# Cross-trip semaphore handshakes rebuilt around initial credits issued by the GpSimd engine

A Trainium2 kernel in raw Bass, reviewed for correctness before it was run.

## The reference

~~~python
import numpy as np
import jax
import jax.numpy as jnp
def _softmax(x, axis=-1):
    return jax.nn.softmax(x, axis=axis)
def _gelu(x):
    return jax.nn.gelu(x, approximate=True)
def _silu(x):
    return jax.nn.silu(x)
def _sigmoid(x):
    return jax.nn.sigmoid(x)
def _layernorm(x, axis=-1, eps=1e-05):
    m = jnp.mean(x, axis=axis, keepdims=True)
    v = jnp.var(x, axis=axis, keepdims=True)
    return (x - m) / jnp.sqrt(v + eps)
def _scatter_add(tgt, idx, src, axis=0):
    return tgt.at[idx].add(src)
def _segment_sum(src, seg, n):
    return jax.ops.segment_sum(src, seg, n)
kernel_name = 'mk_adj_resnorm_d4_adj_r2_cc016d'
def setup_inputs(seed: int=0):
    np.random.seed(seed)
    _w = jnp.asarray
    def _rec_inputs():
        import jax
        import jax.numpy as jnp
        _gk = jax.random.key(seed)
        x = 7.34e-05 + 1 * jax.random.normal(jax.random.fold_in(_gk, 1), (64, 128, 256), jnp.float32)
        _a = jax.random.bernoulli(jax.random.fold_in(_gk, 2), 0.015625, (128, 128))
        _a = jnp.logical_or(_a, jnp.swapaxes(_a, -1, -2))
        _a = jnp.logical_or(_a, jnp.eye(128, dtype=bool))
        _af = _a.astype(jnp.float32)
        adj = _af
        return (x, adj)
    x, adj = _rec_inputs()
    def _L0_gnn_setup():
        import jax, jax.numpy as jnp
        import numpy as np
        B, N, D, H = (16, 1025, 256, 8)
        LN_EPS = 1e-05
        def _make_mask(key, n):
            n_proto = n - 1
            adj = jax.random.bernoulli(key, 0.03, (n_proto, n_proto)).astype(jnp.float32)
            adj = jnp.clip(adj + adj.T + jnp.eye(n_proto, dtype=jnp.float32), 0.0, 1.0)
            mask = jnp.zeros((n, n), dtype=jnp.float32)
            mask = mask.at[0, :].set(1.0).at[:, 0].set(1.0)
            mask = mask.at[1:, 1:].set(adj)
            return mask
        key = jax.random.key(seed)
        ks = jax.random.split(key, 7)
        s = 1.0 / np.sqrt(D)
        return {'x': jax.random.normal(ks[0], (B, N, D), dtype=jnp.float32), 'w_qkv': jax.random.uniform(ks[1], (D, 3 * D), dtype=jnp.float32, minval=-s, maxval=s), 'w_proj': jax.random.uniform(ks[2], (D, D), dtype=jnp.float32, minval=-s, maxval=s), 'b_proj': jnp.zeros((D,), dtype=jnp.float32), 'ln_gamma': jnp.ones((D,), dtype=jnp.float32), 'ln_beta': jnp.zeros((D,), dtype=jnp.float32), 'attn_mask': _make_mask(ks[3], N)}
    _L0_gnn_all = _L0_gnn_setup()
    _L0_gnn_in = {k: v for k, v in _L0_gnn_all.items() if k in ('w_qkv', 'w_proj', 'b_proj', 'ln_gamma', 'ln_beta')}
    del _L0_gnn_all
    def _L1_gnn_setup():
        import jax, jax.numpy as jnp
        import numpy as np
        B, N, D, T = (64, 128, 256, 3)
        def _lin(v, W, b):
            return jnp.einsum('...i,oi->...o', v, W) + b
        key = jax.random.key(seed)
        ks = jax.random.split(key, 12)
        s2 = 1.0 / np.sqrt(2 * D)
        s1 = 1.0 / np.sqrt(D)
        return {'x': jax.random.normal(ks[0], (B, N, D), jnp.float32), 'in_mat': jax.random.uniform(ks[1], (N, N), jnp.float32) / N, 'out_mat': jax.random.uniform(ks[2], (N, N), jnp.float32) / N, 'w3_w': jax.random.normal(ks[3], (D, 2 * D), jnp.float32) * s2, 'w3_b': jnp.zeros((D,), jnp.float32), 'u3_w': jax.random.normal(ks[4], (D, D), jnp.float32) * s1, 'u3_b': jnp.zeros((D,), jnp.float32), 'w4_w': jax.random.normal(ks[5], (D, 2 * D), jnp.float32) * s2, 'w4_b': jnp.zeros((D,), jnp.float32), 'w5_w': jax.random.normal(ks[6], (D, 2 * D), jnp.float32) * s2, 'w5_b': jnp.zeros((D,), jnp.float32), 'u5_w': jax.random.normal(ks[7], (D, D), jnp.float32) * s1, 'u5_b': jnp.zeros((D,), jnp.float32)}
    _L1_gnn_all = _L1_gnn_setup()
    _L1_gnn_in = {k: v for k, v in _L1_gnn_all.items() if k in ('w3_w', 'w3_b', 'u3_w', 'u3_b', 'w4_w', 'w4_b', 'w5_w', 'w5_b', 'u5_w', 'u5_b')}
    del _L1_gnn_all
    def _L2_gnn_setup():
        import jax, jax.numpy as jnp
        import numpy as np
        ALPHA = 0.2
        key = jax.random.key(seed)
        k0, k1, k2, k3 = jax.random.split(key, 4)
        B, N, C, F = (64, 512, 256, 256)
        x = jax.random.normal(k0, (B, N, C), dtype=jnp.float32)
        W = jax.random.normal(k1, (C, F), dtype=jnp.float32) * (1.414 / np.sqrt(C + F))
        a = jax.random.normal(k2, (2 * F, 1), dtype=jnp.float32) * (1.414 / np.sqrt(2 * F + 1))
        beta = jnp.ones((1,), dtype=jnp.float32)
        mask = (jax.random.uniform(k3, (N, N)) < 0.3).astype(jnp.float32)
        return {'x': x, 'W': W, 'a': a, 'beta': beta, 'mask': mask}
    _L2_gnn_all = _L2_gnn_setup()
    _L2_gnn_in = {k: v for k, v in _L2_gnn_all.items() if k in ('W', 'a', 'beta')}
    del _L2_gnn_all
    def _L3_gnn_setup():
        import jax, jax.numpy as jnp
        import numpy as np
        B, N, D = (8, 1024, 256)
        key = jax.random.key(seed)
        k1, k2, k3, k4, k5 = jax.random.split(key, 5)
        neuron_states = jax.random.normal(k1, (B, N, D), dtype=jnp.float32)
        adjacency = jax.random.randint(k2, (N, N), 0, 2).astype(jnp.float32)
        scale = 1.0 / np.sqrt(D)
        Wq = jax.random.normal(k3, (D, D), dtype=jnp.float32) * scale
        Wk = jax.random.normal(k4, (D, D), dtype=jnp.float32) * scale
        Wv = jax.random.normal(k5, (D, D), dtype=jnp.float32) * scale
        return {'neuron_states': neuron_states, 'adjacency': adjacency, 'Wq': Wq, 'Wk': Wk, 'Wv': Wv}
    _L3_gnn_all = _L3_gnn_setup()
    _L3_gnn_in = {k: v for k, v in _L3_gnn_all.items() if k in ('Wq', 'Wk', 'Wv')}
    del _L3_gnn_all
    return {'x': x, 'adj': adj, 'L0_gnn_w_qkv': _L0_gnn_in['w_qkv'], 'L0_gnn_w_proj': _L0_gnn_in['w_proj'], 'L0_gnn_b_proj': _L0_gnn_in['b_proj'], 'L0_gnn_ln_gamma': _L0_gnn_in['ln_gamma'], 'L0_gnn_ln_beta': _L0_gnn_in['ln_beta'], 'L1_gnn_w3_w': _L1_gnn_in['w3_w'], 'L1_gnn_w3_b': _L1_gnn_in['w3_b'], 'L1_gnn_u3_w': _L1_gnn_in['u3_w'], 'L1_gnn_u3_b': _L1_gnn_in['u3_b'], 'L1_gnn_w4_w': _L1_gnn_in['w4_w'], 'L1_gnn_w4_b': _L1_gnn_in['w4_b'], 'L1_gnn_w5_w': _L1_gnn_in['w5_w'], 'L1_gnn_w5_b': _L1_gnn_in['w5_b'], 'L1_gnn_u5_w': _L1_gnn_in['u5_w'], 'L1_gnn_u5_b': _L1_gnn_in['u5_b'], 'L2_gnn_W': _L2_gnn_in['W'], 'L2_gnn_a': _L2_gnn_in['a'], 'L2_gnn_beta': _L2_gnn_in['beta'], 'L3_gnn_Wq': _L3_gnn_in['Wq'], 'L3_gnn_Wk': _L3_gnn_in['Wk'], 'L3_gnn_Wv': _L3_gnn_in['Wv']}
def reference(x, adj, L0_gnn_w_qkv, L0_gnn_w_proj, L0_gnn_b_proj, L0_gnn_ln_gamma, L0_gnn_ln_beta, L1_gnn_w3_w, L1_gnn_w3_b, L1_gnn_u3_w, L1_gnn_u3_b, L1_gnn_w4_w, L1_gnn_w4_b, L1_gnn_w5_w, L1_gnn_w5_b, L1_gnn_u5_w, L1_gnn_u5_b, L2_gnn_W, L2_gnn_a, L2_gnn_beta, L3_gnn_Wq, L3_gnn_Wk, L3_gnn_Wv):
    import jax
    import jax.numpy as jnp
    def _L0_gnn_ref(x, w_qkv, w_proj, b_proj, ln_gamma, ln_beta, attn_mask):
        import jax, jax.numpy as jnp
        import numpy as np
        B, N, D, H = (16, 1025, 256, 8)
        LN_EPS = 1e-05
        def _make_mask(key, n):
            n_proto = n - 1
            adj = jax.random.bernoulli(key, 0.03, (n_proto, n_proto)).astype(jnp.float32)
            adj = jnp.clip(adj + adj.T + jnp.eye(n_proto, dtype=jnp.float32), 0.0, 1.0)
            mask = jnp.zeros((n, n), dtype=jnp.float32)
            mask = mask.at[0, :].set(1.0).at[:, 0].set(1.0)
            mask = mask.at[1:, 1:].set(adj)
            return mask
        b, n, d = x.shape
        hd = d // H
        scale = hd ** (-0.5)
        qkv = (x @ w_qkv).reshape(b, n, 3, H, hd).transpose(2, 0, 3, 1, 4)
        q, k, v = (qkv[0], qkv[1], qkv[2])
        attn = jnp.einsum('bhnd,bhmd->bhnm', q, k) * scale
        attn = jnp.where(attn_mask[None, None] == 0, -jnp.inf, attn)
        attn = jax.nn.softmax(attn, axis=-1)
        o = jnp.einsum('bhnm,bhmd->bhnd', attn, v).transpose(0, 2, 1, 3).reshape(b, n, d)
        o = o @ w_proj + b_proj
        mu = jnp.mean(o, axis=-1, keepdims=True)
        var = jnp.mean(jnp.square(o - mu), axis=-1, keepdims=True)
        ln = (o - mu) * jax.lax.rsqrt(var + LN_EPS) * ln_gamma + ln_beta
        return o + ln
    def _L1_gnn_ref(x, in_mat, out_mat, w3_w, w3_b, u3_w, u3_b, w4_w, w4_b, w5_w, w5_b, u5_w, u5_b):
        import jax, jax.numpy as jnp
        import numpy as np
        B, N, D, T = (64, 128, 256, 3)
        def _lin(v, W, b):
            return jnp.einsum('...i,oi->...o', v, W) + b
        h = x
        for _ in range(T):
            a_in = jnp.einsum('nm,bmd->bnd', in_mat, h)
            a_out = jnp.einsum('nm,bmd->bnd', out_mat, h)
            av = jnp.concatenate([a_in, a_out], axis=-1)
            z = jax.nn.sigmoid(_lin(av, w3_w, w3_b) + _lin(h, u3_w, u3_b))
            r = jax.nn.sigmoid(_lin(av, w4_w, w4_b) + _lin(h, u3_w, u3_b))
            hv = jnp.tanh(_lin(av, w5_w, w5_b) + _lin(r * h, u5_w, u5_b))
            h = (1.0 - z) * h + z * hv
        return h
    def _L2_gnn_ref(x, W, a, beta, mask):
        import jax, jax.numpy as jnp
        import numpy as np
        ALPHA = 0.2
        F_ = W.shape[1]
        h = jnp.einsum('bnc,cf->bnf', x, W)
        a1, a2 = (a[:F_, 0], a[F_:, 0])
        s1 = jnp.einsum('bnf,f->bn', h, a1)
        s2 = jnp.einsum('bnf,f->bn', h, a2)
        e = jax.nn.leaky_relu(s1[:, :, None] + s2[:, None, :], negative_slope=ALPHA)
        e = e * mask[None, :, :]
        att = jax.nn.softmax(e, axis=2)
        h_prime = jnp.einsum('bij,bjf->bif', att, h)
        return jax.nn.elu(h_prime + beta * h)
    def _L3_gnn_ref(neuron_states, adjacency, Wq, Wk, Wv):
        import jax, jax.numpy as jnp
        import numpy as np
        B, N, D = (8, 1024, 256)
        q = jnp.einsum('bnd,ed->bne', neuron_states, Wq)
        k = jnp.einsum('bnd,ed->bne', neuron_states, Wk)
        v = jnp.einsum('bnd,ed->bne', neuron_states, Wv)
        rel = jnp.einsum('bnd,bmd->bnm', q, k)
        rel = adjacency.T[None, :, :] * rel
        rel = rel / jnp.linalg.norm(rel, axis=2, keepdims=True)
        return jnp.einsum('bnm,bmd->bnd', rel, v)
    x = _layernorm(x + _L0_gnn_ref(x, L0_gnn_w_qkv, L0_gnn_w_proj, L0_gnn_b_proj, L0_gnn_ln_gamma, L0_gnn_ln_beta, adj), axis=-1)
    x = _layernorm(x + _L1_gnn_ref(x, adj, adj, L1_gnn_w3_w, L1_gnn_w3_b, L1_gnn_u3_w, L1_gnn_u3_b, L1_gnn_w4_w, L1_gnn_w4_b, L1_gnn_w5_w, L1_gnn_w5_b, L1_gnn_u5_w, L1_gnn_u5_b), axis=-1)
    x = _layernorm(x + _L2_gnn_ref(x, L2_gnn_W, L2_gnn_a, L2_gnn_beta, adj), axis=-1)
    x = _layernorm(x + _L3_gnn_ref(x, adj, L3_gnn_Wq, L3_gnn_Wk, L3_gnn_Wv), axis=-1)
    return x
_drawn_inputs = setup_inputs
def setup_inputs(seed=0):
    import zlib
    import numpy as np
    out = dict(_drawn_inputs(seed))
    spreads = {'L0_gnn_b_proj': (0.0, 0.1),
     'L0_gnn_ln_gamma': (1.0, 0.2),
     'L0_gnn_ln_beta': (0.0, 0.1),
     'L1_gnn_w3_b': (0.0, 0.1),
     'L1_gnn_u3_b': (0.0, 0.1),
     'L1_gnn_w4_b': (0.0, 0.8),
     'L1_gnn_w5_b': (0.0, 0.1),
     'L1_gnn_u5_b': (0.0, 0.1)}
    factors = {}
    for name, (base, spread) in spreads.items():
        noise = np.random.default_rng([zlib.crc32(name.encode()), seed]).standard_normal(out[name].shape)
        drawn = base * np.exp(spread * noise) if base else spread * noise
        out[name] = jnp.asarray(drawn.astype(out[name].dtype))
    for name, factor in factors.items():
        out[name] = (out[name] * factor).astype(out[name].dtype)
    return out
~~~

## The kernel before

This version passed the check below.

Parts that the change does not touch are left out, as marked.

~~~python
from contextlib import ExitStack
import concourse.bass as bass
from concourse import mybir
F32 = mybir.dt.float32
F32R = mybir.dt.float32r
F16 = mybir.dt.float16
ALU = mybir.AluOpType
ACT = mybir.ActivationFunctionType
AX_X = mybir.AxisListType.X
P = 128
HEADS = 8
LN_EPS = 1e-5
ALPHA = 0.2
STEPS = 3
GR = 4
GROUPS = (0, 1)
FAR = -30000.0
W3, W4, W5, U3, U5, WM, WV = range(7)
class Signal:
    def __init__(self, ctx, nc, name, per_trip):
        self.sems = [ctx.enter_context(nc.semaphore(f"{name}_{g}")) for g in GROUPS]
        self.per_trip = per_trip
    def __getitem__(self, g):
        return self.sems[g]
    def at(self, trip, k):
        return trip * self.per_trip + k
def gnn_stack_kernel(nc, x, adj, w_qkv, w_proj, b_proj, ln_gamma, ln_beta, w3_w, w3_b, u3_w, u3_b, w4_w, w4_b,
                     w5_w, w5_b, u5_w, u5_b, gat_w, gat_a, gat_beta, wq, wk, wv, out):
    B, N, D = x.shape
    HD = D // HEADS
    SCALE = float(HD) ** -0.5
    KC = D // P
    TRIPS = B // (GR * len(GROUPS))
    COLS = GR * N
    HW = HD + 1
    assert N == P and COLS == 512 and KC == 2 and B % (GR * len(GROUPS)) == 0
    with ExitStack() as ctx:
        def sb(name, shape, dt):
            return ctx.enter_context(nc.sbuf_tensor(name, shape, dt))
        def sem(name):
            return ctx.enter_context(nc.semaphore(name))
        def sig(name, per_trip):
            return Signal(ctx, nc, name, per_trip)
        def per_group(name, shape, dt):
            return [sb(f"{name}_{g}", shape, dt) for g in GROUPS]
        ps = ctx.enter_context(nc.psum_tensor("ps", [P, 8, 512], F32))
        def bank(g, b):
            return ps[:, 4 * g + b, :]
        def banks(g, b, n):
            return ps[:, 4 * g + b:4 * g + b + n, :]
        ident = sb("ident", [P, P], F32)
        ident16 = sb("ident16", [P, P], F16)
        ones = sb("ones", [P, 2], F32)
        gate_cell = sb("gate_cell", [P, 1], F32)
        neg_half = sb("neg_half", [P, GR], F32)
        adj_sb = sb("adj_sb", [P, N], F32)
        adjT16 = sb("adjT16", [P, N], F16)
        far_id = sb("far_id", [P, P], F16)
        far16 = sb("far16", [P, 2, N], F16)
        qkv_hi = sb("qkv_hi", [P, KC, 3 * D], F32R)
        qkv_lo = sb("qkv_lo", [P, KC, 3 * D], F32R)
        proj_hi = sb("proj_hi", [P, KC, D], F32R)
        proj_lo = sb("proj_lo", [P, KC, D], F32R)
        wt_hi = sb("wt_hi", [P, 6, KC, D], F32R)
        wt_lo = sb("wt_lo", [P, 6, KC, D], F32R)
        gat_hi = sb("gat_hi", [P, KC, D + 2], F32R)
        gat_lo = sb("gat_lo", [P, KC, D + 2], F32R)
        wa2_hi = sb("wa2_hi", [P, KC, P], F32R)
        wa2_lo = sb("wa2_lo", [P, KC, P], F32R)
        beta_col = sb("beta_col", [P, 1], F32)
        bproj_row = sb("bproj_row", [P, D], F32)
        gamma_row = sb("gamma_row", [P, D], F32)
        lnbeta_row = sb("lnbeta_row", [P, D], F32)
        bias_raw = sb("bias_raw", [P, 5, KC], F32)
        bias_sum = sb("bias_sum", [P, 3, KC], F32)
        bias_act = sb("bias_act", [P, 3, KC], F32)
        x_in = per_group("x_in", [P, GR, D], F32)
        fT_hi = per_group("fT_hi", [P, KC, COLS], F32R)
        fT_lo = per_group("fT_lo", [P, KC, COLS], F32R)
        q_hi = per_group("q_hi", [P, KC, COLS], F16)
        q_lo = per_group("q_lo", [P, KC, COLS], F16)
        v_hi = per_group("v_hi", [P, GR, HEADS, HW], F16)
        v_lo = per_group("v_lo", [P, GR, HEADS, HW], F16)
        row_max = per_group("row_max", [P, HEADS], F32)
        neg_max = per_group("neg_max", [P, HEADS], F32)
        inv_sum = per_group("inv_sum", [P, HEADS], F32)
# ... lines 87 to 108 left out
        mov_lo = per_group("mov_lo", [P, KC, 2, 4, P], F32R)
        def rows_of(t, first=0, size=GR * D):
            return t[:, :, :].rearrange("p a b -> p (a b)")[:, first:first + size]
        def as_rows(t):
            return rows_of(t).rearrange("p (i d) -> p i d", d=D)
        prob = [rows_of(t).rearrange("p (s n) -> p s n", n=N) for t in tz]
        out_sb = [as_rows(t) for t in tz]
        temp = [as_rows(t) for t in hT]
        temp2 = [as_rows(t) for t in tr]
        k_hi, k_lo = ([t[:, 2 * n:2 * n + 2, :].bitcast(F16) for t in resid] for n in range(2))
        pT_hi, pT_lo = ([t[:, n, :].bitcast(F16).rearrange("p (s m) -> p s m", m=N) for t in rh] for n in range(2))
        h16_hi = [as_rows(t) for t in q_hi]
        h16_lo = [as_rows(t) for t in q_lo]
        g_hi = [as_rows(t) for t in aT_hi]
        g_lo = [as_rows(t) for t in aT_lo]
        edge = [t[:, 0, :].rearrange("p (i n) -> p i n", n=N) for t in rh]
        edge2 = [t[:, 1, :].rearrange("p (i n) -> p i n", n=N) for t in rh]
        eT_hi = [t[:, 0, :].rearrange("p (i n) -> p i n", n=N) for t in rh_hi]
        eT_lo = [t[:, 0, :].rearrange("p (i n) -> p i n", n=N) for t in rh_lo]
        pair_raw = [tz[0], tz[1], rh[0]]
        square_raw = [rows_of(t, n, KC * D).rearrange("p (c d) -> p c d", c=KC)
                      for t in (rh[1], hT[0], hT[1]) for n in (0, KC * D)]
        proj_raw = square_raw[5]
        summed = [rows_of(t, n, KC * D).rearrange("p (c d) -> p c d", c=KC)
                  for t in (tr[0], tr[1]) for n in (0, KC * D)]
        qkv_raw = [rows_of(t, 0, 3 * D) for t in feat]
        wv_hi, wv_lo = (rows_of(t[0], 0, KC * D).rearrange("p (c d) -> p c d", c=KC) for t in (aT_hi, aT_lo))
        a_row = rows_of(resid[0], 0, 2 * D)
        a_junk = rows_of(resid[0], 2 * D, D)
        gat_raw = rows_of(resid[1], 0, KC * (D + 2)).rearrange("p (c d) -> p c d", c=KC)
        ld_weights = sem("ld_weights")
        ident_made = sem("ident_made")
        prep_v = sem("prep_v")
        prep_pe = sem("prep_pe")
        prep_done = sem("prep_done")
        stored = sem("stored")
        x_loaded = sig("x_loaded", 16)
        t_ps = sig("t_ps", 2 * 5)
        t_hi = sig("t_hi", 2 * 5)
        t_lo = sig("t_lo", 2 * 5)
        qkv_ps, qkv_hid, qkv_lod = sig("qkv_ps", 6), sig("qkv_hid", 6), sig("qkv_lod", 6)
        score_ps = sig("score_ps", GR)
        max_step = sig("max_step", 2 * GR)
        prob_done = sig("prob_done", GR)
        pT_ps = sig("pT_ps", 2 * GR)
        pT_hid, pT_lod = sig("pT_hid", 2 * GR), sig("pT_lod", 2 * GR)
        pv_ps = sig("pv_ps", GR)
        o_step = sig("o_step", 2 * GR)
        proj_ps = sig("proj_ps", 2)
        proj_done = sig("proj_done", 2)
        xo_done = sig("xo_done", 1)
        xob_done = sig("xob_done", 1)
        scaled_done = sig("scaled_done", 1)
        resid_done = sig("resid_done", 4)
        moment = sig("moment", 3 * 5)
        rstd_done = sig("rstd_done", 5)
        nmr_done = sig("nmr_done", 5)
        norm_done = sig("norm_done", 5)
        hT_done = sig("hT_done", 2)
        h16_hid = sig("h16_hid", 1 + 2 * (STEPS - 1))
        h16_lod = sig("h16_lod", 1 + 2 * (STEPS - 1))
        a_ps, a_hid, a_lod = sig("a_ps", 2 * STEPS), sig("a_hid", 2 * STEPS), sig("a_lod", 2 * STEPS)
        z_ps, z_done = sig("z_ps", 2 * STEPS), sig("z_done", 2 * STEPS)
        r_ps, r_done = sig("r_ps", 2 * STEPS), sig("r_done", 2 * STEPS)
        rh_step = sig("rh_step", 6 * STEPS)
        hv_ps, hv_done = sig("hv_ps", 2 * STEPS), sig("hv_done", 2 * STEPS)
        h_step = sig("h_step", 6 * STEPS)
        hs_hid, hs_lod = sig("hs_hid", 2 * (STEPS - 1)), sig("hs_lod", 2 * (STEPS - 1))
        hn_ps = sig("hn_ps", 2 * STEPS)
        gat_ps = sig("gat_ps", 1)
        s1_done, gh_done, gb_done, gl_done = sig("s1_done", 1), sig("gh_done", 1), sig("gb_done", 1), sig("gl_done", 1)
        s2_ps = sig("s2_ps", 1)
        s12_done = sig("s12_done", 1)
        edge_step = sig("edge_step", 4)
        eexp_done = sig("eexp_done", 1)
        einv_done = sig("einv_done", 1)
        eT_ps, eT_hid, eT_lod = sig("eT_ps", 1), sig("eT_hid", 1), sig("eT_lod", 1)
        gp_ps = sig("gp_ps", 2)
        gp_done = sig("gp_done", 2)
        clip_done = sig("clip_done", 1)
        elu_exp = sig("elu_exp", 1)
        elu_done = sig("elu_done", 1)
        tq_ps, tq_hid, tq_lod = sig("tq_ps", 2), sig("tq_hid", 2), sig("tq_lod", 2)
        rv_ps = sig("rv_ps", 2)
        vv_hid, vv_lod = sig("vv_hid", 1), sig("vv_lod", 1)
        rel_done = sig("rel_done", 1)
        sq_done = sig("sq_done", 1)
        rel_hid, rel_lod = sig("rel_hid", 1), sig("rel_lod", 1)
        ss_ps = sig("ss_ps", 1)
        ss_done = sig("ss_done", 1)
        rn_done = sig("rn_done", 1)
        ov_ps = sig("ov_ps", 2)
        out_stored = [sem(f"out_stored_{g}") for g in GROUPS]
        INNER, AFTER0, AFTER1, AFTER2, AFTER3 = range(5)
        x_rows = x.rearrange("b n d -> n b d")
        out_rows = out.rearrange("b n d -> n b d")
        def row_of(v):
            return v.rearrange("(a d) -> a d", a=1)
        def adj_rows(n):
            return adj_sb[:, :].unsqueeze(1).to_broadcast([P, n, N])
        loads = [
            (adj_sb[:, :], adj),
            (qkv_raw[0], w_qkv[0:P, :]),
            (qkv_raw[1], w_qkv[P:2 * P, :]),
            (proj_raw, w_proj.rearrange("(c p) o -> p c o", p=P)),
            (pair_raw[0][:, :, :], w3_w.rearrange("(c p) i -> p c i", p=P)),
            (pair_raw[1][:, :, :], w4_w.rearrange("(c p) i -> p c i", p=P)),
            (pair_raw[2][:, :, :], w5_w.rearrange("(c p) i -> p c i", p=P)),
            (square_raw[0], u3_w.rearrange("(c p) i -> p c i", p=P)),
            (square_raw[1], u5_w.rearrange("(c p) i -> p c i", p=P)),
            (square_raw[2], wv.rearrange("(c p) i -> p c i", p=P)),
            (square_raw[3], wq.rearrange("(c p) i -> p c i", p=P)),
            (square_raw[4], wk.rearrange("(c p) i -> p c i", p=P)),
            (gat_raw[:, :, 0:D], gat_w.rearrange("(c p) o -> p c o", p=P)),
            (a_row, gat_a.rearrange("k a -> a k").to_broadcast([P, 2 * D])),
            (beta_col[:, :], row_of(gat_beta).to_broadcast([P, 1])),
            (bproj_row[:, :], row_of(b_proj).to_broadcast([P, D])),
            (gamma_row[:, :], row_of(ln_gamma).to_broadcast([P, D])),
            (lnbeta_row[:, :], row_of(ln_beta).to_broadcast([P, D])),
        ] + [
            (bias_raw[:, n, c:c + 1], v[c * P:(c + 1) * P].rearrange("(p a) -> p a", a=1))
            for n, v in enumerate((w3_b, w4_b, w5_b, u3_b, u5_b)) for c in range(KC)
        ]
        block = ctx.enter_context(nc.Block())
        @block.sync
        def _(sp):
            for dst, src in loads:
                sp.dma_start(dst, src).then_inc(ld_weights, 16)
            with sp.Fori(0, TRIPS) as trip:
                for g in GROUPS:
                    sp.wait_ge(xo_done[g], xo_done.at(trip, 0))
                    sp.dma_start(x_in[g][:, :, :], x_rows[:, bass.ds(trip * (2 * GR) + g * GR, GR), :]) \
                        .then_inc(x_loaded[g], 16)
        @block.gpsimd
        def _(pool):
            nc.gpsimd.memset(ident[:, :], 0.0).then_inc(ident_made, 1)
            pool.wait_ge(ident_made, 1)
            nc.gpsimd.affine_select(out=ident[:, :], in_=ident[:, :], compare_op=ALU.not_equal, fill=1.0, base=0,
                                    pattern=[[-1, P]], channel_multiplier=1).then_inc(ident_made, 1)
            nc.gpsimd.memset(neg_half[:, :], -0.5).then_inc(ident_made, 1)
            nc.gpsimd.memset(ones[:, :], 1.0).then_inc(ident_made, 1)
            for g in GROUPS:
                nc.gpsimd.memset(v_hi[g][:, :, :, HD:HW], 1.0).then_inc(ident_made, 1)
                nc.gpsimd.memset(v_lo[g][:, :, :, HD:HW], 0.0).then_inc(ident_made, 1)
            pool.wait_ge(ld_weights, 16 * len(loads))
            def rsqrt_of(g, n, trip):
                pool.wait_ge(moment[g], moment.at(trip, 3 * n + 3))
                nc.gpsimd.tensor_tensor(rstd[g][:, :], var_eps[g][:, :], neg_half[:, :], ALU.pow) \
                    .then_inc(rstd_done[g], 1)
            with pool.Fori(0, TRIPS) as trip:
                for g in GROUPS:
                    pool.wait_ge(proj_done[g], proj_done.at(trip, 2))
                    nc.gpsimd.tensor_tensor(temp2[g][:, :, :], x_in[g][:, :, :], resid[g][:, :, :], ALU.add) \
                        .then_inc(xo_done[g], 1)
                    pool.wait_ge(xo_done[g], xo_done.at(trip, 1))
                    nc.gpsimd.tensor_tensor(temp2[g][:, :, :], temp2[g][:, :, :],
                                            lnbeta_row[:, :].unsqueeze(1).to_broadcast([P, GR, D]), ALU.add) \
                        .then_inc(xob_done[g], 1)
                    rsqrt_of(g, INNER, trip)
                for n in (AFTER0, AFTER1, AFTER2):
                    for g in GROUPS:
                        rsqrt_of(g, n, trip)
                for g in GROUPS:
                    pool.wait_ge(ss_done[g], ss_done.at(trip, 1))
                    nc.gpsimd.tensor_tensor(rel_norm[g][:, :], sq_sum[g][:, :], neg_half[:, :], ALU.pow) \
                        .then_inc(rn_done[g], 1)
                for g in GROUPS:
                    rsqrt_of(g, AFTER3, trip)
        @block.tensor
        def _(pe):
            def split_mm(dst, w_hi, w_lo, m_hi, m_lo, start=True, stop=True):
                n = 0
                for c in range(KC):
                    for a, b in ((w_hi, m_hi), (w_hi, m_lo), (w_lo, m_hi)):
                        last = nc.tensor.matmul(dst, a(c), b(c), start=start and n == 0,
                                                stop=stop and n == 3 * KC - 1, skip_group_check=not (start and stop))
                        n += 1
                return last
            def transposed(g, s, src, trip):
                for c in range(KC):
                    for i in range(GR):
# ... lines 290 to 305 left out
            pe.wait_ge(prep_done, 1)
            with pe.Fori(0, TRIPS) as trip:
                for g in GROUPS:
                    pe.wait_ge(x_loaded[g], x_loaded.at(trip, 16))
                    pe.wait_ge(ss_done[g], ss_done.at(trip, 0))
                    pe.wait_ge(eT_lod[g], eT_lod.at(trip, 0))
                    transposed(g, 0, x_in, trip)
                for g in GROUPS:
                    pe.wait_ge(resid_done[g], resid_done.at(trip, 0))
                    pe.wait_ge(t_lo[g], t_lo.at(trip, 2))
                    for c in range(KC):
# ... lines 317 to 382 left out
                for g in GROUPS:
                    pe.wait_ge(norm_done[g], norm_done.at(trip, AFTER0 + 1))
                    transposed(g, 2, feat, trip)
                def gate(g, b, c, w, f_hi, f_lo, start, stop):
                    return split_mm(bank(g, b + c),
                                    lambda k: wt_hi[:, w, k, c * P:(c + 1) * P],
                                    lambda k: wt_lo[:, w, k, c * P:(c + 1) * P],
# ... lines 390 to 450 left out
                for g in GROUPS:
                    pe.wait_ge(eexp_done[g], eexp_done.at(trip, 1))
                    for i in range(GR):
                        last = nc.tensor.transpose(bank(g, 1)[:, i * N:(i + 1) * N], edge2[g][:, i, :], ident[:, :])
                    last.then_inc(eT_ps[g], 1)
                for g in GROUPS:
                    pe.wait_ge(eT_lod[g], eT_lod.at(trip, 1))
                    for b in range(2):
                        for j in range(2):
# ... lines 460 to 499 left out
        def _(act):
            def high_part(g, dst, s, trip):
                for c in range(KC):
                    act.wait_ge(t_ps[g], t_ps.at(trip, 2 * s + c + 1))
                    nc.scalar.activation(dst[g][:, c, :], bank(g, c), ACT.Copy).then_inc(t_hi[g], 1)
            def normalised(g, n, dst, trip):
                act.wait_ge(nmr_done[g], nmr_done.at(trip, n + 1))
                for i in range(GR):
                    last = nc.scalar.activation(dst[g][:, i, :], resid[g][:, i, :], ACT.Identity,
                                                scale=rstd[g][:, i:i + 1], bias=neg_mr[g][:, i:i + 1])
                last.then_inc(norm_done[g], 1)
            act.wait_ge(prep_done, 1)
            with act.Fori(0, TRIPS) as trip:
                for g in GROUPS:
                    high_part(g, fT_hi, 0, trip)
                for g in GROUPS:
                    for c in range(KC):
                        act.wait_ge(qkv_ps[g], qkv_ps.at(trip, c + 1))
                        nc.scalar.activation(q_hi[g][:, c, :], bank(g, 2 + c), ACT.Copy).then_inc(qkv_hid[g], 1)
                    for c in range(KC):
                        act.wait_ge(qkv_ps[g], qkv_ps.at(trip, 2 + c + 1))
                        nc.scalar.activation(k_hi[g][:, c, :], bank(g, c), ACT.Copy).then_inc(qkv_hid[g], 1)
                for g in GROUPS:
                    for b in range(2):
                        act.wait_ge(qkv_ps[g], qkv_ps.at(trip, 4 + b + 1))
                        nc.scalar.activation(v_hi[g][:, 2 * b:2 * b + 2, :, 0:HD],
                                             bank(g, 2 + b).rearrange("p (i h d) -> p i h d", i=2, h=HEADS),
                                             ACT.Copy).then_inc(qkv_hid[g], 1)
                for i in range(GR):
                    for g in GROUPS:
                        act.wait_ge(max_step[g], max_step.at(trip, 2 * i + 2))
                        if i == 0:
                            act.wait_ge(out_stored[g], trip * 16)
                        for s in range(HEADS):
                            last = nc.scalar.activation(prob[g][:, s, :],
                                                        bank(g, s // 2)[:, (s % 2) * N:(s % 2 + 1) * N], ACT.Exp,
                                                        bias=neg_max[g][:, s:s + 1], scale=SCALE)
                        last.then_inc(prob_done[g], 1)
                    for g in GROUPS:
                        for b in range(2):
                            act.wait_ge(pT_ps[g], pT_ps.at(trip, 2 * i + b + 1))
                            nc.scalar.activation(pT_hi[g][:, 4 * b:4 * b + 4, :], bank(g, b), ACT.Copy) \
                                .then_inc(pT_hid[g], 1)
                for g in GROUPS:
                    high_part(g, fT_hi, 1, trip)
                for g in GROUPS:
                    normalised(g, INNER, temp, trip)
                for g in GROUPS:
                    normalised(g, AFTER0, feat, trip)
                for g in GROUPS:
                    for c in range(KC):
                        act.wait_ge(t_ps[g], t_ps.at(trip, 4 + c + 1))
                        nc.scalar.activation(fT_hi[g][:, c, :], bank(g, c), ACT.Copy).then_inc(t_hi[g], 1)
                        nc.scalar.activation(hT[g][:, c, :], bank(g, c), ACT.Copy).then_inc(hT_done[g], 1)
                for t in range(STEPS):
                    for g in GROUPS:
                        for c in range(KC):
                            act.wait_ge(a_ps[g], a_ps.at(trip, 2 * t + c + 1))
                            nc.scalar.activation(aT_hi[g][:, c, :], bank(g, c), ACT.Copy).then_inc(a_hid[g], 1)
                    for g in GROUPS:
                        for c in range(KC):
                            act.wait_ge(z_ps[g], z_ps.at(trip, 2 * t + c + 1))
                            nc.scalar.activation(tz[g][:, c, :], bank(g, 2 + c), ACT.Tanh,
                                                 bias=bias_act[:, 0, c:c + 1], scale=0.5).then_inc(z_done[g], 1)
                        for c in range(KC):
                            act.wait_ge(r_ps[g], r_ps.at(trip, 2 * t + c + 1))
                            nc.scalar.activation(tr[g][:, c, :], bank(g, c), ACT.Tanh,
                                                 bias=bias_act[:, 1, c:c + 1], scale=0.5).then_inc(r_done[g], 1)
                    for g in GROUPS:
                        for c in range(KC):
                            act.wait_ge(hv_ps[g], hv_ps.at(trip, 2 * t + c + 1))
                            nc.scalar.activation(rh[g][:, c, :], bank(g, 2 + c), ACT.Tanh,
                                                 bias=bias_act[:, 2, c:c + 1], scale=1.0).then_inc(hv_done[g], 1)
                    if t < STEPS - 1:
                        for g in GROUPS:
                            for b in range(2):
                                act.wait_ge(hn_ps[g], hn_ps.at(trip, 2 * t + b + 1))
                                nc.scalar.activation(h16_hi[g][:, 2 * b:2 * b + 2, :], bank(g, b), ACT.Copy) \
                                    .then_inc(h16_hid[g], 1)
# ... lines 579 to 582 left out
                for g in GROUPS:
                    act.wait_ge(gat_ps[g], gat_ps.at(trip, 1))
                    nc.scalar.activation(g_hi[g][:, :, :], banks(g, 0, 4)[:, :, 0:D], ACT.Copy).then_inc(gh_done[g], 1)
                    act.wait_ge(s1_done[g], s1_done.at(trip, 1))
                    nc.scalar.activation(temp[g][:, :, :], banks(g, 0, 4)[:, :, 0:D], ACT.Copy,
                                         scale=beta_col[:, 0:1]).then_inc(gb_done[g], 1)
                for g in GROUPS:
                    act.wait_ge(s2_ps[g], s2_ps.at(trip, 1))
                    for i in range(GR):
                        last = nc.scalar.activation(edge[g][:, i, :], bank(g, 0)[:, i * N:(i + 1) * N],
                                                    ACT.Identity, bias=s1[g][:, i:i + 1], scale=1.0)
                    last.then_inc(s12_done[g], 1)
                for g in GROUPS:
                    act.wait_ge(edge_step[g], edge_step.at(trip, 4))
                    for i in range(GR):
                        last = nc.scalar.activation(edge2[g][:, i, :], edge2[g][:, i, :], ACT.Exp,
                                                    bias=e_max[g][:, i:i + 1], scale=1.0, accum_out=e_sum[g][:, i:i + 1])
                    last.then_inc(eexp_done[g], 1)
                for g in GROUPS:
                    act.wait_ge(eT_ps[g], eT_ps.at(trip, 1))
                    nc.scalar.activation(eT_hi[g][:, :, :], bank(g, 1), ACT.Copy).then_inc(eT_hid[g], 1)
                for g in GROUPS:
                    act.wait_ge(clip_done[g], clip_done.at(trip, 1))
                    nc.scalar.activation(temp2[g][:, :, :], temp2[g][:, :, :], ACT.Exp).then_inc(elu_exp[g], 1)
                for g in GROUPS:
                    normalised(g, AFTER2, feat, trip)
                for g in GROUPS:
                    high_part(g, fT_hi, 4, trip)
                for g in GROUPS:
                    for c in range(KC):
                        act.wait_ge(tq_ps[g], tq_ps.at(trip, c + 1))
                        nc.scalar.activation(mov_hi[g][:, c, :, 0:4:3, :],
                                             bank(g, 2 + c).rearrange("p (a q n) -> p a q n", a=2, q=2), ACT.Copy) \
                            .then_inc(tq_hid[g], 1)
                for g in GROUPS:
                    act.wait_ge(rv_ps[g], rv_ps.at(trip, 2))
                    for odd in range(2):
                        src = banks(g, 0, 4)[:, odd:4:2, P - odd * P:P - odd * P + D]
                        last = nc.scalar.activation(g_hi[g][:, odd:GR:2, :], src, ACT.Copy)
                    last.then_inc(vv_hid[g], 1)
                for g in GROUPS:
                    act.wait_ge(rel_done[g], rel_done.at(trip, 1))
                    nc.scalar.activation(edge2[g][:, :, :], edge[g][:, :, :], ACT.Square).then_inc(sq_done[g], 1)
                for g in GROUPS:
                    act.wait_ge(nmr_done[g], nmr_done.at(trip, AFTER3 + 1))
                    for i in range(GR):
                        last = nc.scalar.activation(out_sb[g][:, i, :], resid[g][:, i, :], ACT.Identity,
                                                    scale=rstd[g][:, i:i + 1], bias=neg_mr[g][:, i:i + 1])
                    last.then_inc(norm_done[g], 1)
                    act.wait_ge(norm_done[g], norm_done.at(trip, AFTER3 + 1))
                    act.dma_start(out_rows[:, bass.ds(trip * (2 * GR) + g * GR, GR), :], out_sb[g][:, :, :]) \
                        .then_inc(out_stored[g], 16)
            for g in GROUPS:
                act.wait_ge(out_stored[g], TRIPS * 16)
        @block.vector
        def _(dve):
            v = nc.vector
            def f32(t):
                return t.bitcast(F32)
            dve.wait_ge(ld_weights, 16 * len(loads))
            dve.wait_ge(ident_made, 8)
            for n in range(3):
                v.tensor_tensor(summed[n], pair_raw[n][:, :, 0:D], pair_raw[n][:, :, D:2 * D], ALU.add) \
                    .then_inc(prep_v, 1)
            v.tensor_scalar(summed[3], square_raw[1], 0.5, None, ALU.mult).then_inc(prep_v, 1)
            for c in range(KC):
                for n in range(2):
                    v.tensor_tensor_reduce(out=a_junk, in0=gat_raw[:, c, 0:D], in1=a_row[:, n * D:(n + 1) * D],
                                           scale=1.0, scalar=0.0, op0=ALU.mult, op1=ALU.add,
                                           accum_out=gat_raw[:, c, D + n:D + n + 1]).then_inc(prep_v, 1)
                    dve.wait_ge(prep_v, 4 + 2 * c + n + 1)
            v.tensor_tensor(bias_sum[:, 0:2, :], bias_raw[:, 0:2, :],
                            bias_raw[:, 3:4, :].to_broadcast([P, 2, KC]), ALU.add).then_inc(prep_v, 1)
            v.tensor_tensor(bias_sum[:, 2, :], bias_raw[:, 2, :], bias_raw[:, 4, :], ALU.add).then_inc(prep_v, 1)
            v.tensor_scalar(far_id[:, :], ident[:, :], FAR, None, ALU.mult).then_inc(prep_v, 1)
            v.tensor_scalar(far16[:, :, :], adj_rows(2), 0.0, -FAR, ALU.is_equal, ALU.mult).then_inc(prep_v, 1)
            for c in range(KC):
                v.tensor_copy(qkv_hi[:, c, :], qkv_raw[c]).then_inc(prep_v, 1)
            v.tensor_copy(proj_hi[:, :, :], proj_raw).then_inc(prep_v, 1)
            v.tensor_copy(gat_hi[:, :, :], gat_raw[:, :, :]).then_inc(prep_v, 1)
            dve.wait_ge(prep_v, 16)
            v.tensor_scalar(bias_act[:, 0:2, :], bias_sum[:, 0:2, :], 0.5, None, ALU.mult).then_inc(prep_v, 1)
            v.tensor_copy(bias_act[:, 2, :], bias_sum[:, 2, :]).then_inc(prep_v, 1)
            for c in range(KC):
                v.tensor_tensor(qkv_lo[:, c, :], qkv_raw[c], f32(qkv_hi[:, c, :]), ALU.subtract).then_inc(prep_v, 1)
# ... lines 668 to 691 left out
            v.memset(a_junk[:, 0:1], 0.0).then_inc(prep_done, 1)
            def low_part(g, s, trip):
                for c in range(KC):
                    dve.wait_ge(t_hi[g], t_hi.at(trip, 2 * s + c + 1))
                    v.tensor_tensor(fT_lo[g][:, c, :], bank(g, c), f32(fT_hi[g][:, c, :]), ALU.subtract) \
                        .then_inc(t_lo[g], 1)
            def moments(g, n, trip):
                for i in range(GR):
                    last = v.bn_stats(stats[g][:, i, :], resid[g][:, i, :])
# ... lines 701 to 707 left out
                v.tensor_scalar(var_eps[g][:, :], mean_var[g][:, :, 1], LN_EPS, None, ALU.add).then_inc(moment[g], 1)
            def shift(g, n, trip):
                dve.wait_ge(rstd_done[g], rstd_done.at(trip, n + 1))
                v.scalar_tensor_tensor(neg_mr[g][:, :], mean_var[g][:, :, 0], -1.0, rstd[g][:, :], ALU.mult, ALU.mult) \
                    .then_inc(nmr_done[g], 1)
            with dve.Fori(0, TRIPS) as trip:
                for g in GROUPS:
                    low_part(g, 0, trip)
# ... lines 716 to 765 left out
                for g in GROUPS:
# ... lines 767 to 772 left out
                    v.tensor_tensor(resid[g][:, :, :], temp[g][:, :, :], temp2[g][:, :, :], ALU.add) \
                        .then_inc(resid_done[g], 1)
                    dve.wait_ge(resid_done[g], resid_done.at(trip, 1))
                    moments(g, AFTER0, trip)
                for g in GROUPS:
# ... lines 778 to 789 left out
                for t in range(STEPS):
# ... lines 791 to 828 left out
                    for g in GROUPS:
# ... lines 830 to 835 left out
                        else:
                            dve.wait_ge(hn_ps[g], hn_ps.at(trip, 2 * STEPS))
                            v.tensor_tensor(resid[g][:, :, :].rearrange("p i d -> p (i d)"),
                                            banks(g, 0, 2).rearrange("p b d -> p (b d)"),
                                            feat[g][:, :, :].rearrange("p i d -> p (i d)"), ALU.add) \
                                .then_inc(resid_done[g], 1)
                            dve.wait_ge(resid_done[g], resid_done.at(trip, 2))
                            moments(g, AFTER1, trip)
                for g in GROUPS:
# ... lines 845 to 864 left out
                for g in GROUPS:
                    dve.wait_ge(eexp_done[g], eexp_done.at(trip, 1))
                    v.reciprocal(e_inv[g][:, :], e_sum[g][:, :]).then_inc(einv_done[g], 1)
                    dve.wait_ge(eT_hid[g], eT_hid.at(trip, 1))
                    v.tensor_tensor(eT_lo[g][:, :, :], bank(g, 1).rearrange("p (i n) -> p i n", i=GR),
                                    f32(eT_hi[g][:, :, :]), ALU.subtract).then_inc(eT_lod[g], 1)
                for g in GROUPS:
                    dve.wait_ge(einv_done[g], einv_done.at(trip, 1))
# ... lines 873 to 881 left out
                for g in GROUPS:
# ... lines 883 to 886 left out
                    v.scalar_tensor_tensor(resid[g][:, :, :], temp[g][:, :, :], -1.0, feat[g][:, :, :], ALU.add, ALU.add) \
                        .then_inc(resid_done[g], 1)
                    dve.wait_ge(resid_done[g], resid_done.at(trip, 3))
                    moments(g, AFTER2, trip)
                for g in GROUPS:
# ... lines 892 to 916 left out
                for g in GROUPS:
                    dve.wait_ge(ss_ps[g], ss_ps.at(trip, 1))
                    v.tensor_copy(sq_sum[g][:, :], bank(g, 0)[:, 0:2 * GR:2]).then_inc(ss_done[g], 1)
                for g in GROUPS:
                    dve.wait_ge(rn_done[g], rn_done.at(trip, 1))
                    for b in range(2):
                        dve.wait_ge(ov_ps[g], ov_ps.at(trip, b + 1))
                        for j in range(2):
                            i = 2 * b + j
                            last = v.scalar_tensor_tensor(resid[g][:, i, :], bank(g, 2 + b)[:, j * D:(j + 1) * D],
                                                          rel_norm[g][:, i:i + 1], feat[g][:, i, :], ALU.mult, ALU.add)
                    last.then_inc(resid_done[g], 1)
                    dve.wait_ge(resid_done[g], resid_done.at(trip, 4))
                    moments(g, AFTER3, trip)
                for g in GROUPS:
                    shift(g, AFTER3, trip)
_INS = ['x', 'adj', 'L0_gnn_w_qkv', 'L0_gnn_w_proj', 'L0_gnn_b_proj', 'L0_gnn_ln_gamma', 'L0_gnn_ln_beta',
# ... lines 934 to 936 left out
_OUTS = [((64, 128, 256), 'float32')]
def kernel(**inputs):
# ... lines 939 to 944 left out
    for name in _INS:
        a = _np.ascontiguousarray(inputs[name])
        arrays[f"in_{name}_dram"] = a
        args.append(nc.dram_tensor(f"in_{name}_dram", a.shape, _mybir.dt.from_np(a.dtype), kind="ExternalInput").ap())
    for i, (shape, dtype) in enumerate(_OUTS):
        dt = _mybir.dt.from_np(_np.dtype(dtype))
        args.append(nc.dram_tensor(f"out_{i}_dram", shape, dt, kind="ExternalOutput").ap())
    gnn_stack_kernel(nc, *args)
    r = _run(nc, [arrays], core_ids=[0])
    got = tuple(r.results[0][f"out_{i}_dram"] for i in range(len(_OUTS)))
    return got[0]
~~~

## The change

Five semaphore families carry buffer-release handshakes from one trip of the main loop to the next: xo_done, resid_done, eT_lod, ss_done and out_stored. The change gives each a starting credit of one, issued by a small GpSimd memset before the loop, and `Signal.at` adds that credit to every threshold. The first-trip wait is then met by a real increment instead of by a threshold of zero. out_stored becomes a `Signal` like the others, the unused `stored` semaphore goes, and GpSimd no longer waits for the weight loads before entering its loop.

~~~diff
--- before.py
+++ after.py
@@ -16,15 +16,15 @@
 GROUPS = (0, 1)
 FAR = -30000.0
 W3, W4, W5, U3, U5, WM, WV = range(7)
 class Signal:
-    def __init__(self, ctx, nc, name, per_trip):
+    def __init__(self, ctx, nc, name, per_trip, credit):
         self.sems = [ctx.enter_context(nc.semaphore(f"{name}_{g}")) for g in GROUPS]
-        self.per_trip = per_trip
+        self.per_trip, self.credit = per_trip, credit
     def __getitem__(self, g):
         return self.sems[g]
     def at(self, trip, k):
-        return trip * self.per_trip + k
+        return trip * self.per_trip + (k + self.credit)
 def gnn_stack_kernel(nc, x, adj, w_qkv, w_proj, b_proj, ln_gamma, ln_beta, w3_w, w3_b, u3_w, u3_b, w4_w, w4_b,
                      w5_w, w5_b, u5_w, u5_b, gat_w, gat_a, gat_beta, wq, wk, wv, out):
     B, N, D = x.shape
     HD = D // HEADS
@@ -38,10 +38,10 @@
         def sb(name, shape, dt):
             return ctx.enter_context(nc.sbuf_tensor(name, shape, dt))
         def sem(name):
             return ctx.enter_context(nc.semaphore(name))
-        def sig(name, per_trip):
-            return Signal(ctx, nc, name, per_trip)
+        def sig(name, per_trip, credit=0):
+            return Signal(ctx, nc, name, per_trip, credit)
         def per_group(name, shape, dt):
             return [sb(f"{name}_{g}", shape, dt) for g in GROUPS]
         ps = ctx.enter_context(nc.psum_tensor("ps", [P, 8, 512], F32))
         def bank(g, b):
@@ -51,8 +51,9 @@
         ident = sb("ident", [P, P], F32)
         ident16 = sb("ident16", [P, P], F16)
         ones = sb("ones", [P, 2], F32)
         gate_cell = sb("gate_cell", [P, 1], F32)
+        credit_cell = sb("credit_cell", [P, 1], F32)
         neg_half = sb("neg_half", [P, GR], F32)
         adj_sb = sb("adj_sb", [P, N], F32)
         adjT16 = sb("adjT16", [P, N], F16)
         far_id = sb("far_id", [P, P], F16)
@@ -140,9 +141,8 @@
         ident_made = sem("ident_made")
         prep_v = sem("prep_v")
         prep_pe = sem("prep_pe")
         prep_done = sem("prep_done")
-        stored = sem("stored")
         x_loaded = sig("x_loaded", 16)
         t_ps = sig("t_ps", 2 * 5)
         t_hi = sig("t_hi", 2 * 5)
         t_lo = sig("t_lo", 2 * 5)
@@ -155,12 +155,12 @@
         pv_ps = sig("pv_ps", GR)
         o_step = sig("o_step", 2 * GR)
         proj_ps = sig("proj_ps", 2)
         proj_done = sig("proj_done", 2)
-        xo_done = sig("xo_done", 1)
+        xo_done = sig("xo_done", 1, credit=1)
         xob_done = sig("xob_done", 1)
         scaled_done = sig("scaled_done", 1)
-        resid_done = sig("resid_done", 4)
+        resid_done = sig("resid_done", 4, credit=1)
         moment = sig("moment", 3 * 5)
         rstd_done = sig("rstd_done", 5)
         nmr_done = sig("nmr_done", 5)
         norm_done = sig("norm_done", 5)
@@ -181,9 +181,9 @@
         s12_done = sig("s12_done", 1)
         edge_step = sig("edge_step", 4)
         eexp_done = sig("eexp_done", 1)
         einv_done = sig("einv_done", 1)
-        eT_ps, eT_hid, eT_lod = sig("eT_ps", 1), sig("eT_hid", 1), sig("eT_lod", 1)
+        eT_ps, eT_hid, eT_lod = sig("eT_ps", 1), sig("eT_hid", 1), sig("eT_lod", 1, credit=1)
         gp_ps = sig("gp_ps", 2)
         gp_done = sig("gp_done", 2)
         clip_done = sig("clip_done", 1)
         elu_exp = sig("elu_exp", 1)
@@ -194,12 +194,12 @@
         rel_done = sig("rel_done", 1)
         sq_done = sig("sq_done", 1)
         rel_hid, rel_lod = sig("rel_hid", 1), sig("rel_lod", 1)
         ss_ps = sig("ss_ps", 1)
-        ss_done = sig("ss_done", 1)
+        ss_done = sig("ss_done", 1, credit=1)
         rn_done = sig("rn_done", 1)
         ov_ps = sig("ov_ps", 2)
-        out_stored = [sem(f"out_stored_{g}") for g in GROUPS]
+        out_stored = sig("out_stored", 16, credit=1)
         INNER, AFTER0, AFTER1, AFTER2, AFTER3 = range(5)
         x_rows = x.rearrange("b n d -> n b d")
         out_rows = out.rearrange("b n d -> n b d")
         def row_of(v):
@@ -249,9 +249,11 @@
             nc.gpsimd.memset(ones[:, :], 1.0).then_inc(ident_made, 1)
             for g in GROUPS:
                 nc.gpsimd.memset(v_hi[g][:, :, :, HD:HW], 1.0).then_inc(ident_made, 1)
                 nc.gpsimd.memset(v_lo[g][:, :, :, HD:HW], 0.0).then_inc(ident_made, 1)
-            pool.wait_ge(ld_weights, 16 * len(loads))
+            for g in GROUPS:
+                for credited in (xo_done, ss_done, eT_lod, resid_done, out_stored):
+                    nc.gpsimd.memset(credit_cell[:, :], 0.0).then_inc(credited[g], 1)
             def rsqrt_of(g, n, trip):
                 pool.wait_ge(moment[g], moment.at(trip, 3 * n + 3))
                 nc.gpsimd.tensor_tensor(rstd[g][:, :], var_eps[g][:, :], neg_half[:, :], ALU.pow) \
                     .then_inc(rstd_done[g], 1)
@@ -528,9 +530,9 @@
                 for i in range(GR):
                     for g in GROUPS:
                         act.wait_ge(max_step[g], max_step.at(trip, 2 * i + 2))
                         if i == 0:
-                            act.wait_ge(out_stored[g], trip * 16)
+                            act.wait_ge(out_stored[g], out_stored.at(trip, 0))
                         for s in range(HEADS):
                             last = nc.scalar.activation(prob[g][:, s, :],
                                                         bank(g, s // 2)[:, (s % 2) * N:(s % 2 + 1) * N], ACT.Exp,
                                                         bias=neg_max[g][:, s:s + 1], scale=SCALE)
@@ -632,9 +634,9 @@
                     act.wait_ge(norm_done[g], norm_done.at(trip, AFTER3 + 1))
                     act.dma_start(out_rows[:, bass.ds(trip * (2 * GR) + g * GR, GR), :], out_sb[g][:, :, :]) \
                         .then_inc(out_stored[g], 16)
             for g in GROUPS:
-                act.wait_ge(out_stored[g], TRIPS * 16)
+                act.wait_ge(out_stored[g], out_stored.at(TRIPS, 0))
         @block.vector
         def _(dve):
             v = nc.vector
             def f32(t):
~~~

## The check

The check is the build for the chip, then a run in the instruction-level simulator with its race detector on. The run must end, and the outputs must be finite and agree with the reference within bounds. The ways it can end:

A. it passes
B. a data race: two accesses to the same memory (SBUF, PSUM or DRAM) that nothing orders, a PSUM bank conflict among them
C. a semaphore race: a wait that different increments can meet, or an increment or clear that is not ordered with a wait and can change what the wait sees
D. deadlock or hang: instructions wait on each other for ever, whether the build finds the cycle, the simulator stops, or the run times out
E. NaN or inf turns up in an output or on the way
F. wrong values: finite, but they differ from the reference by more than the check allows
G. a read of memory that was never written or still holds another tile's data, or an access out of bounds
H. the build refuses the kernel: no space, an operand or instruction that the hardware rules do not allow, or a check of the builder such as low-precision accumulation
I. the chip stops the program with an error

## The review, before the run

**Counts.** `at` now returns `trip * per_trip + (k + credit)`, so every wait written through it moves by the same amount as the semaphore. The credit loop runs once per group over five families, which gives exactly one increment per semaphore.
- xo_done: SP needs 1 on trip 0 and the credit supplies it. GpSimd's own `xo_done.at(trip, 1)` needs 2, which is the credit plus its first add.
- resid_done: four DVE increments per trip. Trip 0 waits are 1 (PE), then 2, 3, 4, 5. Trip 1 starts at 5.
- eT_lod and ss_done: PE waits for 1, later consumers for 2, and trip 1 starts at 2.
- out_stored: ACT waits for 1, then 17, 33 and so on. The final wait is `at(TRIPS, 0)` = 8·16+1 = 129, which equals 1 + 8·16.

Both raw `* 16` waits on out_stored were converted. All visible waits on the other credited families use `.at`.

**Deadlock.** The credits depend only on earlier GpSimd memsets and its own `ident_made` wait. They sit before the GpSimd loop, so SP, PE and ACT cannot starve.

**Two sources on one semaphore.** ss_done, eT_lod and resid_done now take increments from GpSimd and DVE. A wait would be ambiguous if DVE could increment first.
- PE waits on ss_done and eT_lod before `transposed(g, 0, x_in, trip)`, and everything DVE does for that group in the loop follows those transposes.
- PE waits on resid_done before the QKV stage. DVE's first resid_done increment comes after that stage, and also after GpSimd's temp2 work.
- out_stored: ACT consumes the credit before its first Exp and issues the store much later in the same program.

In each case the credit is ordered before the other source's first increment, so no different set of increments can meet a threshold.

**DMA semaphore with an offset.** The Trainium skill's "DMA: Bandwidth & Descriptors" advises a dedicated semaphore, zero at first DMA use, with waits at multiples of 16. out_stored breaks that advice. Arithmetically it holds: threshold 16t+1 needs the credit and all 16 increments of every store so far. Only one store per group is in flight, because ACT waits for the previous one before rewriting tz. A checker that enforced the advice would refuse it, but nothing shown does.

**Removed ld_weights wait.** GpSimd's only direct use of loaded weights is `lnbeta_row`. It reads it after `proj_done.at(trip, 2)`, which appears to be DVE's signal, since ACT and GpSimd do not raise it. DVE passed `dve.wait_ge(ld_weights, 16 * len(loads))` at its start, so the load is ordered transitively. x_in already reaches GpSimd the same way, through PE's x_loaded wait.

**credit_cell.** This place deserves the least trust. Ten GpSimd memsets write the same [P, 1] cell with no wait between them. Nothing reads it, the value is always 0.0, and each Q7 core rewrites only its own partitions. The Trainium skill's "GPSIMD Engine Reference" warns about a read of another core's partitions, which is not this. Elsewhere the author does wait between DVE writes of `a_junk`, which hints that same-engine write-after-write might be reported. If it is, the result is a data race here. In-order writes of one queue to one cell are the more likely reading.

**Space and build.** The cell is 4 bytes per partition. The listed tensors, with sizes inferred for the omitted ones, come to about 209,300 bytes against roughly 212,992 usable. There are about 155 semaphores. memset on GpSimd to fp32 SBUF is already used.

**Numerics and addresses.** No arithmetic, layout, dtype or PSUM bank changes. credit_cell is never read.

Chances: A 0.62, B 0.17, C 0.10, D 0.03, E 0.005, F 0.01, G 0.01, H 0.045, I 0.01.

Forecast: A

## The result

The version failed with a data race.

~~~text
RaceCondition: Single-core race (core 0)
WRITE(credit_cell) without proper synchronization with prior op WRITE(credit_cell) which is Pool instruction #14, but this WRITE is only synchronized with Pool instructions through #5.
Prior Instruction I-118 :  PL Memset out=[dt.float32@credit_cell_set:[[1, 128], [1, 1]]] mode=Const constant=0  update:S[xo_done_0]++1
Current Instruction I-119 :  PL Memset out=[dt.float32@credit_cell_set:[[1, 128], [1, 1]]] mode=Const constant=0  update:S[ss_done_0]++1
~~~

## The repair

A later version passed the same check. Against the failing version:

~~~diff
--- before.py
+++ after.py
@@ -46,19 +46,19 @@
         ps = ctx.enter_context(nc.psum_tensor("ps", [P, 8, 512], F32))
         def bank(g, b):
             return ps[:, 4 * g + b, :]
         def banks(g, b, n):
             return ps[:, 4 * g + b:4 * g + b + n, :]
         ident = sb("ident", [P, P], F32)
         ident16 = sb("ident16", [P, P], F16)
         ones = sb("ones", [P, 2], F32)
         gate_cell = sb("gate_cell", [P, 1], F32)
-        credit_cell = sb("credit_cell", [P, 1], F32)
+        credit_cell = sb("credit_cell", [P, len(GROUPS), 5], F32)
         neg_half = sb("neg_half", [P, GR], F32)
         adj_sb = sb("adj_sb", [P, N], F32)
         adjT16 = sb("adjT16", [P, N], F16)
         far_id = sb("far_id", [P, P], F16)
         far16 = sb("far16", [P, 2, N], F16)
         qkv_hi = sb("qkv_hi", [P, KC, 3 * D], F32R)
         qkv_lo = sb("qkv_lo", [P, KC, 3 * D], F32R)
         proj_hi = sb("proj_hi", [P, KC, D], F32R)
         proj_lo = sb("proj_lo", [P, KC, D], F32R)
@@ -245,20 +245,20 @@
             pool.wait_ge(ident_made, 1)
             nc.gpsimd.affine_select(out=ident[:, :], in_=ident[:, :], compare_op=ALU.not_equal, fill=1.0, base=0,
                                     pattern=[[-1, P]], channel_multiplier=1).then_inc(ident_made, 1)
             nc.gpsimd.memset(neg_half[:, :], -0.5).then_inc(ident_made, 1)
             nc.gpsimd.memset(ones[:, :], 1.0).then_inc(ident_made, 1)
             for g in GROUPS:
                 nc.gpsimd.memset(v_hi[g][:, :, :, HD:HW], 1.0).then_inc(ident_made, 1)
                 nc.gpsimd.memset(v_lo[g][:, :, :, HD:HW], 0.0).then_inc(ident_made, 1)
             for g in GROUPS:
-                for credited in (xo_done, ss_done, eT_lod, resid_done, out_stored):
-                    nc.gpsimd.memset(credit_cell[:, :], 0.0).then_inc(credited[g], 1)
+                for n, credited in enumerate((xo_done, ss_done, eT_lod, resid_done, out_stored)):
+                    nc.gpsimd.memset(credit_cell[:, g, n:n + 1], 0.0).then_inc(credited[g], 1)
             def rsqrt_of(g, n, trip):
                 pool.wait_ge(moment[g], moment.at(trip, 3 * n + 3))
                 nc.gpsimd.tensor_tensor(rstd[g][:, :], var_eps[g][:, :], neg_half[:, :], ALU.pow) \
                     .then_inc(rstd_done[g], 1)
             with pool.Fori(0, TRIPS) as trip:
                 for g in GROUPS:
                     pool.wait_ge(proj_done[g], proj_done.at(trip, 2))
                     nc.gpsimd.tensor_tensor(temp2[g][:, :, :], x_in[g][:, :, :], resid[g][:, :, :], ALU.add) \
                         .then_inc(xo_done[g], 1)
~~~

## Which parts matter

Each of these was run through the same check:

- only the part of the repair at lines 55 to 55 (from `credit_cell = sb("credit_cell", [P, 1], F32)`) of the failing version: failed with a data race, as before
- only the part of the repair at lines 254 to 255 (from `for credited in (xo_done, ss_done, eT_lod, resid_done, out_stored):`) of the failing version: was refused by the build ("IndexError: too many indices for AP: access pattern is 2-dimensional, but 3 were indexed /   line 954, in kernel: gnn_stack_kernel(nc, *args) /   line 242, in gnn_stack_kernel: @block.gpsimd")

## Why

**Fault.** The new loop in the GpSimd block writes one cell ten times:

`nc.gpsimd.memset(credit_cell[:, :], 0.0).then_inc(credited[g], 1)`

`credit_cell` is a single `[P, 1]` tensor. The loop covers two groups and five families, so ten memsets write the same bytes. Each raises a different semaphore: `xo_done`, `ss_done`, `eT_lod`, `resid_done` and `out_stored`, once per group. GpSimd waits on none of them between one memset and the next.

**Order of events.** The message names the first pair that overlaps. The prior instruction raises `xo_done_0` and the current one raises `ss_done_0`. These are the first and second memsets of the loop with `g` equal to 0. Both have the output `credit_cell_set:[[1, 128], [1, 1]]`.

For these GpSimd memsets the checker does not count program order as an ordering between two writes. It asks for a semaphore wait that covers the earlier write.

The only GpSimd wait before the credit loop is `pool.wait_ge(ident_made, 1)`, which covers only the first memset of `ident`. Counting back from #14 passes the four `v_hi` and `v_lo` memsets (#13 to #10), `ones` (#9), `neg_half` (#8) and `affine_select` (#7). If one more instruction is counted between `affine_select` and the `ident` memset, the `ident` memset is #5. That matches "only synchronized with Pool instructions through #5". That further instruction is inferred from this fit.

The deleted `pool.wait_ge(ld_weights, 16 * len(loads))` is not the cause. `ld_weights` is raised by the SP loads, so a wait on it orders no GpSimd memset against another. Restoring it was not run.

**Repair.** The repair has two parts, and the part runs show that neither works alone.
- `credit_cell = sb("credit_cell", [P, len(GROUPS), 5], F32)` gives ten columns. Alone it failed with the same data race, because `credit_cell[:, :]` still covers the whole tensor in every memset.
- `nc.gpsimd.memset(credit_cell[:, g, n:n + 1], 0.0)` gives each credit its own column. Alone it was refused with `IndexError: too many indices for AP`, because the old tensor has two dimensions.

Together they leave no byte written by two credit memsets. The memsets remain unordered among themselves, but nothing now depends on their order. The repair therefore removes the conflict and does not hide it.

**Lines with no part in it.** The repair leaves alone `Signal.credit`, the shifted thresholds, the conversion of `out_stored` to a `Signal`, the removal of `stored` and the dropped `ld_weights` wait. The repaired version passes with all of them.

**Not settled.** The tool reports one pair and stops. The remaining pairs among the ten memsets have the same form, but no message for them is shown. A wait between consecutive memsets on the semaphore just raised might also order them; this was not run.

## On a chip

The code shows no harm on a chip from these overlapping writes: every memset writes 0.0, nothing reads `credit_cell`, and the increments come with each memset whichever write lands last. The Trainium skill's "GPSIMD Engine Reference" says each Q7 core serves its own 16 partitions and warns about a later instruction reading another core's writes, which does not happen here. The starting offset on `out_stored`, which DMAs raise, is a separate question that a pass in the simulator does not settle for a chip. No chip run is shown.

## The review in hindsight

The review named the right place and the right mechanism, then forecast A with 0.62 against 0.17 for B. The step that went wrong is "In-order writes of one queue to one cell are the more likely reading." It assumed, without support, that the race detector takes issue order on one engine as synchronization. It also leaned on "Nothing reads it, the value is always 0.0", which bears on harm but not on whether two accesses are ordered.

The kernel that had passed held the counter-evidence, and the review mentioned it only as a hint. In the preparation loop, `dve.wait_ge(prep_v, 4 + 2 * c + n + 1)` follows every `tensor_tensor_reduce`. The inputs are read only at columns no `accum_out` writes, and each `accum_out` has its own column, so the only bytes two consecutive reduces share in conflict are `out=a_junk`. That is a write-after-write on one engine to scratch, the same shape as `credit_cell`, and it carries a wait. The wait after the last reduce also guards the `accum_out` columns that the copy into `gat_hi` reads.

The counts of credits against thresholds, the order of the two sources on each semaphore and the offset DMA semaphore are consistent with the repaired version, which passed with them unchanged.

## What to carry to other kernels

When dummy instructions are added only to raise semaphores, check where they write. Here the race detector reported two unordered writes to the same bytes although both came from one engine, GpSimd, with equal values and no reader. Give each dummy write its own bytes, as the repair did. A wait in passing code that guards nothing but a scratch output is evidence of what the checker requires and deserves weight.
